# A change to a kernel

A Trainium2 kernel in Tile for eight cores. Each change is traced through the code before it is run; then its result is given, and at the end why.

## The inputs

From the reference program:

~~~python
kernel_name = 'mk_adaln_d1_jaxref_r4_e1bc7a'
_drawn_inputs = setup_float32
def setup_float32(seed: int=0):
    np.random.seed(seed)
    _w = jnp.asarray
    def _L0_attn_setup():
        import jax, jax.numpy as jnp
        import numpy as np
        B, S, HID = (4, 256, 256)
        H, D = (16, 64)
        NEG_INF = -10000000000.0
        def rope_alternate(inputs, position, min_timescale=1.0, max_timescale=10000.0):
            d = inputs.shape[-1]
            half = d // 2
            fraction = 2.0 * jnp.arange(half, dtype=jnp.float32) / d
            timescale = min_timescale * (max_timescale / min_timescale) ** fraction
            sinusoid = position[:, :, None, None] / timescale
            sin, cos = (jnp.sin(sinusoid), jnp.cos(sinusoid))
            first, second = jnp.split(inputs, 2, axis=-1)
            return jnp.concatenate([(first * cos - second * sin).astype(inputs.dtype), (second * cos + first * sin).astype(inputs.dtype)], axis=-1)
        key = jax.random.key(0)
        k1, k2, k3 = jax.random.split(key, 3)
        x = jax.random.normal(k1, (B, S, HID), dtype=jnp.float32)
        wqkv = jax.random.normal(k2, (HID, 3 * H * D), dtype=jnp.float32) * (1.0 / np.sqrt(HID))
        wo = jax.random.normal(k3, (H * D, HID), dtype=jnp.float32) * (1.0 / np.sqrt(H * D))
        return {'x': x, 'wqkv': wqkv, 'wo': wo}
    _L0_attn_in = _L0_attn_setup()
    def _L0_ffn_setup():
        import jax, jax.numpy as jnp
        import numpy as np
        NUM_EXPERTS = 8
        HIDDEN = 256
        FFN = 1024
        BATCH = 2
        SEQ = 512
        key = jax.random.key(0)
        k_x, k_g, k_u, k_d = jax.random.split(key, 4)
        scale_in = 1.0 / np.sqrt(HIDDEN)
        scale_mid = 1.0 / np.sqrt(FFN)
        return {'hidden_states': jax.random.normal(k_x, (BATCH, SEQ, HIDDEN), dtype=jnp.float32), 'Wg': jax.random.normal(k_g, (NUM_EXPERTS, HIDDEN, FFN), dtype=jnp.float32) * scale_in, 'Wu': jax.random.normal(k_u, (NUM_EXPERTS, HIDDEN, FFN), dtype=jnp.float32) * scale_in, 'Wd': jax.random.normal(k_d, (NUM_EXPERTS, FFN, HIDDEN), dtype=jnp.float32) * scale_mid}
    _L0_ffn_in = _L0_ffn_setup()
    _L0_c = _w((lambda *s: np.random.randn(*s).astype(np.float32) * 0.05)(8, 256))
    _L0_wmod = _w((lambda *s: np.random.randn(*s).astype(np.float32) * 0.05)(256, 6 * 256) * 256 ** (-0.5))
    _d = {'L0_attn_x': _L0_attn_in['x'], 'L0_attn_wqkv': _L0_attn_in['wqkv'], 'L0_attn_wo': _L0_attn_in['wo'], 'L0_ffn_Wg': _L0_ffn_in['Wg'], 'L0_ffn_Wu': _L0_ffn_in['Wu'], 'L0_ffn_Wd': _L0_ffn_in['Wd'], 'L0_c': _L0_c, 'L0_wmod': _L0_wmod}
    _x0 = _d['L0_attn_x']
    _d['L0_attn_x'] = jax.random.normal(jax.random.fold_in(jax.random.key(0), 1), (8, 512, 256), dtype=_x0.dtype)
    del _x0
    return _d
def setup_float32(seed=0):
    import zlib
    import numpy as np
    out = dict(_drawn_inputs(seed))
    spreads = {}
    factors = {}
    for name, (base, spread) in spreads.items():
        noise = np.random.default_rng([zlib.crc32(name.encode()), seed]).standard_normal(out[name].shape)
        drawn = base * np.exp(spread * noise) if base else spread * noise
        out[name] = jnp.asarray(drawn.astype(out[name].dtype))
    for name, factor in factors.items():
        out[name] = (out[name] * factor).astype(out[name].dtype)
    return out
def setup_inputs():
    return {k: jnp.asarray(v).astype(jnp.bfloat16) for k, v in setup_float32(0).items()}
~~~

## The kernel

This version passes the check below.

~~~python
import contextlib
import numpy as np
import ml_dtypes
import concourse.bass as bass
import concourse.tile as tile
from concourse import mybir
BF16 = mybir.dt.bfloat16
F32 = mybir.dt.float32
ALU = mybir.AluOpType
ACTF = mybir.ActivationFunctionType
P = 128
S = 512
NB = 4
HID = 256
KC = 2
H = 16
D = 64
FQ = H * D
E = 8
FFN = 1024
FT = FFN // P
EPS = 1e-5
def input_shard_spec():
    b = ("core_a", "core_b", "hbm")
    return {"L0_attn_x": (b, None, None), "L0_c": (b, None)}
def _rope_tables():
    half = D // 2
    fraction = 2.0 * np.arange(half, dtype=np.float64) / D
    timescale = 10000.0**fraction
    ang = np.arange(S, dtype=np.float64)[None, :] / timescale[:, None]
    cos, sin = np.cos(ang), np.sin(ang)
    ct = np.concatenate([cos] * 4, axis=0)
    st = np.concatenate([sin] * 4, axis=0)
    t = np.stack([ct, st, -st], axis=1).reshape(P, 3, 2, S // 2)
    return np.ascontiguousarray(t.transpose(0, 2, 1, 3)).reshape(P, 3 * S).astype(ml_dtypes.bfloat16)
class DstSplit:
    def __init__(self, halves):
        self.halves = halves
    def __getitem__(self, key):
        p, k, cols = key
        n = S // 2
        a = cols.start // n
        return self.halves[a][p, k, cols.start - a * n : cols.stop - a * n]
def kernel(tc, ins, outs):
    nc = tc.nc
    x_d, wqkv_d, wo_d = ins["L0_attn_x"], ins["L0_attn_wqkv"], ins["L0_attn_wo"]
    wg_d, wu_d, wd_d = ins["L0_ffn_Wg"], ins["L0_ffn_Wu"], ins["L0_ffn_Wd"]
    c_d, wmod_d = ins["L0_c"], ins["L0_wmod"]
    out = outs[0]
    rope_d = nc.inline_tensor(_rope_tables(), name="rope_tables")
    with contextlib.ExitStack() as stack:
        stack.enter_context(tc.manual_schedule())
        cp = stack.enter_context(tc.sbuf_pool(name="const", bufs=1))
        ps = stack.enter_context(tc.psum_pool(name="ps", bufs=1))
        def bank(tag, shape, dtype, bufs=1):
            return ps.tile(shape, dtype, name=tag, tag=tag, bufs=bufs)
        x_sb = cp.tile([P, NB, HID], BF16, name="x_sb")
        c_sb = cp.tile([P, KC], BF16, name="c_sb")
        wmod_sb = cp.tile([P, KC, 6 * HID], BF16, name="wmod_sb", tag="W6")
        wqkv_sb = cp.tile([P, KC, 3 * FQ], BF16, name="wqkv_sb", tag="W12")
        rope_sb = cp.tile([P, 2, 3, S // 2], BF16, name="rope_sb")
        wo_sb = cp.tile([P, FT, HID], BF16, name="wo_sb")
        def load_x(eng, hb):
            eng.dma_start(out=x_sb[:, 2 * hb : 2 * hb + 2], in_=x_d[0, hb * 256 : (hb + 1) * 256].rearrange("(i p) d -> p i d", p=P))
        def load_wmod(eng, lo, hi):
            eng.dma_start(out=wmod_sb[:, :, lo:hi], in_=wmod_d[:, lo:hi].rearrange("(k p) f -> p k f", p=P))
        def load_wqkv(eng, lo, hi):
            eng.dma_start(out=wqkv_sb[:, :, lo:hi], in_=wqkv_d[:, lo:hi].rearrange("(k p) f -> p k f", p=P))
        def load_rope(a):
            nc.sync.dma_start(out=rope_sb[:, a], in_=rope_d[:, a * 3 * S // 2 : (a + 1) * 3 * S // 2].rearrange("p (t s) -> p t s", t=3))
        load_x(nc.sync, 0)
        nc.scalar.dma_start(out=c_sb[:], in_=c_d[0].rearrange("(k p) -> p k", p=P))
        load_wmod(nc.sync, 0, 512)
        load_wqkv(nc.sync, FQ, FQ + S)
        load_wqkv(nc.sync, 0, S)
        load_rope(0)
        load_wqkv(nc.sync, FQ + S, 2 * FQ)
        load_wqkv(nc.sync, S, FQ)
        load_x(nc.sync, 1)
        load_wqkv(nc.sync, 2 * FQ, 3 * FQ)
        load_wmod(nc.sync, 512, 1536)
        load_rope(1)
        nc.sync.dma_start(out=wo_sb[:], in_=wo_d.rearrange("(k p) f -> p k f", p=P))
        wg_sb = [cp.tile([P, KC, FFN], BF16, name=f"wg{e}") for e in range(E)]
        wu_sb = [cp.tile([P, KC, FFN], BF16, name=f"wu{e}") for e in range(E)]
        wd_sb = [cp.tile([P, FT, HID], BF16, name=f"wd{e}") for e in range(E)]
        def load_expert(e, what):
            dst, src = ((wg_sb, wg_d), (wu_sb, wu_d), (wd_sb, wd_d))[what]
            nc.sync.dma_start(out=dst[e][:], in_=src[e].rearrange("(k p) f -> p k f", p=P))
        for what in range(3):
            load_expert(0, what)
        wsrc = cp.tile([P, S], BF16, name="wsrc", tag="M1")
        nc.vector.memset(wsrc[:], 0.0)
        ident = cp.tile([P, P], BF16, name="ident")
        nc.gpsimd.memset(ident[:], 0.0)
        nc.gpsimd.affine_select(out=ident[:], in_=ident[:], compare_op=ALU.not_equal, fill=1.0, base=0, pattern=[[-1, P]], channel_multiplier=1)
        mask = cp.tile([P, S], BF16, name="mask")
        nc.gpsimd.memset(mask[:], 0.0)
        nc.gpsimd.affine_select(out=mask[:, S - P : S], in_=mask[:, S - P : S], compare_op=ALU.is_ge, fill=-8e10, base=0, pattern=[[-1, P]], channel_multiplier=1)
        mhalf = cp.tile([P, NB], F32, name="mhalf")
        nc.gpsimd.memset(mhalf[:], -0.5)
        wk = stack.enter_context(tc.sbuf_pool(name="work", bufs=2))
        st = cp.tile([P, NB, 6], F32, name="st")
        mv = cp.tile([P, 2, NB, 2], F32, name="mv")
        rs = cp.tile([P, 2, NB], F32, name="rs")
        def layer_norm_T(src, blocks, dstT, which):
            layer_norm_stats(src, blocks, which)
            layer_norm_apply(src, blocks, dstT, which)
        def layer_norm_stats(src, blocks, which):
            b0, b1 = blocks[0], blocks[-1] + 1
            for b in blocks:
                sb = wk.tile([P, 6], F32, name="bst", tag="bst")
                nc.vector.bn_stats(sb[:], src[:, b, :])
                nc.vector.bn_aggr(mv[:, which, b, :], sb[:])
            nc.gpsimd.tensor_scalar(rs[:, which, b0:b1], in0=mv[:, which, b0:b1, 1], scalar1=EPS, scalar2=None, op0=ALU.add)
            nc.gpsimd.tensor_tensor(rs[:, which, b0:b1], in0=rs[:, which, b0:b1], in1=mhalf[:, b0:b1], op=ALU.pow)
        def layer_norm_x(src, b, which, tag="mx"):
            xn = wk.tile([P, HID], BF16, name="xn")
            nc.vector.tensor_scalar(xn[:], in0=src[:, b, :], scalar1=mv[:, which, b, 0:1], scalar2=rs[:, which, b : b + 1], op0=ALU.subtract, op1=ALU.mult)
            tp = bank(tag, [P, KC, P], BF16)
            for k in range(KC):
                nc.tensor.transpose(tp[:, k, :], xn[:, k * P : (k + 1) * P], ident[:])
            return tp
        def layer_norm_affine(tp, b, dstT, which):
            for k in range(KC):
                nc.scalar.activation(dstT[:, k, b * P : (b + 1) * P], tp[:, k, :], ACTF.Identity, scale=modT[which][:, 2 + k : 3 + k], bias=modT[which][:, k : k + 1])
        def layer_norm_apply(src, blocks, dstT, which):
            for b in blocks:
                layer_norm_affine(layer_norm_x(src, b, which), b, dstT, which)
        HS = S // 2
        qT = [cp.tile([P, H // 4, 2, HS], BF16, name=f"qT{a}") for a in range(2)]
        kT = [cp.tile([P, H // 4, 2, HS], BF16, name=f"kT{a}") for a in range(2)]
        v_sb = [cp.tile([P, H, D + 1], BF16, name=f"v{b}", tag=f"v{b}") for b in range(NB)]
        for b in range(NB):
            nc.gpsimd.memset(v_sb[b][:, :, D : D + 1], 1.0)
        hT = [cp.tile([P, KC, HS], BF16, name=f"hT{a}") for a in range(2)]
        h2T = [cp.tile([P, KC, HS], BF16, name=f"h2T{a}") for a in range(2)]
        x1 = [cp.tile([P, HID], F32, name=f"x1{b}") for b in range(NB)]
        def qk_unit(a, which, tg, dve_add=False):
            dst, base = ((kT[a], FQ), (qT[a], 0))[which]
            A = bank("g", [P, 2, HS], F32, 2)
            for s_ in range(2):
                c0 = base + (2 * tg + s_) * P
                for k in range(KC):
                    nc.tensor.matmul(A[:, s_, :], lhsT=wperm[:, k, c0 : c0 + P], rhs=hT[a][:, k, :], start=(k == 0), stop=(k == KC - 1))
            a_sb = wk.tile([P, 2, HS], BF16, name="a_sb", tag="hh", bufs=4)
            nc.scalar.copy(a_sb[:], A[:])
            t1 = wk.tile([P, 2, HS], BF16, name="t1", tag="s")
            t2 = wk.tile([P, 2, HS], BF16, name="t2", tag="u_sb")
            nc.vector.tensor_tensor(t1[:], in0=a_sb[:], in1=rope_sb[:, a, 0, :].unsqueeze(1).to_broadcast([P, 2, HS]), op=ALU.mult)
            nc.vector.tensor_tensor(t2[:], in0=a_sb[:], in1=rope_sb[:, a, 1:3, :], op=ALU.mult)
            (nc.vector if dve_add else nc.gpsimd).tensor_tensor(dst[:, tg, :, :], in0=t1[:], in1=t2[:, ::-1, :], op=ALU.add)
        def v_unit(b, hh):
            a = b // 2
            vp = bank("g", [P, S], F32, 2)
            for k in range(KC):
                nc.tensor.matmul(vp[:], lhsT=hT[a][:, k, (b % 2) * P : (b % 2 + 1) * P], rhs=wqkv_sb[:, k, 2 * FQ + hh * S : 2 * FQ + (hh + 1) * S], start=(k == 0), stop=(k == KC - 1))
            eng = nc.scalar.copy if (b + hh) % 2 else nc.vector.tensor_copy
            eng(v_sb[b][:, hh * 8 : (hh + 1) * 8, :D], vp[:].rearrange("p (h d) -> p h d", d=D))
        GH = 4
        class Attn:
            def __init__(self, i, wide):
                self.i, self.W = i, (i + 1) * P
                self.wide = wide
                self.nmax = wk.tile([P, H], F32, name="nmax")
                self.rc = wk.tile([P, H], F32, name="rc")
                self.cx = wk.tile([P, H, D], BF16, name="cx", bufs=1)
                self.lgs, self.mls, self.pTs = {}, {}, {}
                self.mxn = 0
            def mx(self, shape, dtype):
                self.mxn += 1
                return bank("acc" if self.wide and self.mxn % 2 else "mx", shape, dtype)
            def lg(self, p):
                i, W = self.i, self.W
                if self.wide and p % 2:
                    banks = [bank("u", [P, S], F32, 2) for _ in range(2)]
                else:
                    banks = [bank(f"lg{o}", [P, S], F32) for o in range(2)]
                tg, j0 = p // 2, (p % 2) * 2
                for half in range((i + 2) // 2):
                    c0, c1 = half * HS, min(W, (half + 1) * HS)
                    for s_ in range(2):
                        for o in range(2):
                            r0 = (j0 + o) * 32
                            nc.tensor.matmul(banks[o][:, c0:c1], lhsT=qT[i // 2][r0 : r0 + 32, tg, s_, (i % 2) * P : (i % 2 + 1) * P], rhs=kT[half][r0 : r0 + 32, tg, s_, : c1 - c0], start=(s_ == 0), stop=(s_ == 1), tile_position=(r0, 0))
                self.lgs[p] = banks
            def ttr(self, p):
                W = self.W
                for o, lg in enumerate(self.lgs.pop(p)):
                    h = 2 * p + o
                    ml = wk.tile([P, S], F32, name="ml")
                    nc.vector.tensor_tensor_reduce(out=ml[:, :W], in0=lg[:, :W], in1=mask[:, S - W : S], scale=-0.125, scalar=3.0e38, op0=ALU.add, op1=ALU.min, accum_out=self.nmax[:, h : h + 1])
                    self.mls[h] = ml
            def ex(self, p):
                i, W = self.i, self.W
                if p % 2 == 0:
                    self.pr = wk.tile([P, GH, W], BF16, name="pr", tag="pr")
                for o in range(2):
                    h = 2 * p + o
                    nc.scalar.activation(self.pr[:, h % GH, :], self.mls.pop(h)[:, :W], ACTF.Exp, scale=-1.0, bias=self.nmax[:, h : h + 1])
                if p % 2:
                    pT = wk.tile([P, GH * (i + 1), P], BF16, name="pT", tag="t" if self.wide and p % 4 == 1 else "pT")
                    nc.sync.dma_start_transpose(pT[:], self.pr[:].rearrange("p g w -> p (g w)"))
                    next_load(self, p)
                    self.pTs[p // 2] = pT
            def pv(self, g):
                i, pT = self.i, self.pTs.pop(g)
                cps = self.mx([P, GH, D + 1], F32)
                for j in range(GH):
                    h = g * GH + j
                    for kb in range(i + 1):
                        nc.tensor.matmul(cps[:, j, :], lhsT=pT[:, j * (i + 1) + kb, :], rhs=v_sb[kb][:, h, :], start=(kb == 0), stop=(kb == i))
                sl = slice(g * GH, (g + 1) * GH)
                nc.vector.reciprocal(self.rc[:, sl], cps[:, :, D])
                nc.vector.tensor_tensor(self.cx[:, sl, :], in0=cps[:, :, :D], in1=self.rc[:, sl].unsqueeze(2).to_broadcast([P, GH, D]), op=ALU.mult)
            def ctp(self):
                cxf = self.cx[:].rearrange("p h d -> p (h d)")
                ctp = self.mx([P, FT, P], BF16)
                for k in range(FT):
                    nc.tensor.transpose(ctp[:, k, :], cxf[:, k * P : (k + 1) * P], ident[:])
                self.cxT = wk.tile([P, FT, P], BF16, name="cxT", bufs=1)
                nc.scalar.copy(self.cxT[:, : FT // 2], ctp[:, : FT // 2])
                nc.scalar.copy(self.cxT[:, FT // 2 :], ctp[:, FT // 2 :])
            def wo(self):
                i = self.i
                wop = self.mx([P, HID], F32)
                for k in range(FT):
                    nc.tensor.matmul(wop[:], lhsT=self.cxT[:, k, :], rhs=wo_sb[:, k, :], start=(k == 0), stop=(k == FT - 1))
                tmp = wk.tile([P, HID], F32, name="tmp", tag="tmp", bufs=1)
                nc.vector.tensor_tensor(tmp[:], in0=wop[:], in1=gates[:, 0, :], op=ALU.mult)
                nc.vector.tensor_tensor(x1[i][:], in0=tmp[:], in1=x_sb[:, i, :], op=ALU.add)
                layer_norm_stats(X1(), [i], 1)
        class X1:
            def __getitem__(self, key):
                return x1[key[1]][:, :]
        LAG = 2
        class Ffn:
            def __init__(self, a, acc):
                self.a, self.acc = a, acc
                self.pairs = [(e, f) for e in range(E) for f in range(0, FT, 2)]
                self.hh = {}
            def up(self, n):
                e, f = self.pairs[n]
                g = bank("g", [P, 2, HS], F32, 2)
                u = bank("u", [P, 2, HS], F32, 2)
                for dstp, w in ((g, wg_sb[e]), (u, wu_sb[e])):
                    for j in range(2):
                        for k in range(KC):
                            nc.tensor.matmul(dstp[:, j, :], lhsT=w[:, k, (f + j) * P : (f + j + 1) * P], rhs=h2T[self.a][:, k, :], start=(k == 0), stop=(k == KC - 1))
                self.g, self.u = g, u
                self.t = wk.tile([P, 2, HS], F32, name="t")
                nc.scalar.activation(self.t[:], g[:], ACTF.Tanh, scale=0.5)
            def gate(self, n, pool_h):
                s = wk.tile([P, 2, HS], BF16, name="s")
                hh = wk.tile([P, 2, HS], BF16, name="hh", bufs=4)
                if pool_h:
                    u_sb = wk.tile([P, 2, HS], BF16, name="u_sb")
                    nc.scalar.copy(u_sb[:], self.u[:])
                nc.vector.scalar_tensor_tensor(s[:], in0=self.t[:], scalar=1.0, in1=self.g[:], op0=ALU.add, op1=ALU.mult)
                if pool_h:
                    nc.gpsimd.tensor_tensor(hh[:], in0=s[:], in1=u_sb[:], op=ALU.mult)
                else:
                    nc.vector.tensor_tensor(hh[:], in0=s[:], in1=self.u[:], op=ALU.mult)
                self.hh[n] = hh
            def down(self, n):
                if n < 0:
                    return
                e, f = self.pairs[n]
                hh = self.hh.pop(n)
                for j in range(2):
                    for b in range(2):
                        nc.tensor.matmul(self.acc[:, b, :], lhsT=hh[:, j, b * P : (b + 1) * P], rhs=wd_sb[e][:, f + j, :], start=(n == 0 and j == 0 and b == 0), stop=(n == len(self.pairs) - 1 and j == 1), skip_group_check=True)
        def finish(a, acc):
            mine = cp.tile([P, 2, HID], BF16, name=f"mine{a}", tag=f"M{a}")
            for b in range(2):
                tmp = wk.tile([P, HID], F32, name="tmp2", tag="tmp", bufs=1)
                nc.vector.tensor_tensor(tmp[:], in0=acc[:, b, :], in1=gates[:, 1, :], op=ALU.mult)
                nc.vector.tensor_tensor(mine[:, b, :], in0=tmp[:], in1=x1[2 * a + b][:], op=ALU.add)
            every = cp.tile([P, 8, 2 * HID], BF16, name=f"every{a}", tag=("W12", "W8")[a])
            with tc.collective(replica_groups=[list(range(8))], shared_outs=[every[:]], sems=1) as cc:
                (recv,) = cc.sems
                inc = cc.remote_dma_broadcast_einops(every[:], mine[:].rearrange("p b d -> p (b d)"), remote_sem=recv, repeat="R p f -> S p R f")
                cc.wait_inc(recv, inc, acquire=[every[:]])
            for r in range(8):
                nc.sync.dma_start(out=out[r, a * HS : (a + 1) * HS].rearrange("(i p) d -> p i d", p=P), in_=every[:, r, :].rearrange("p (i d) -> p i d", i=2))
        warm = bank("acc", [P, S], F32)
        def warm_up(n):
            for _ in range(n):
                nc.tensor.matmul(warm[:], lhsT=wsrc[:, :P], rhs=wsrc[:], start=True, stop=True)
        warm_up(8)
        layer_norm_stats(x_sb, [0, 1], 0)
        sc = cp.tile([P, KC], BF16, name="sc")
        scb = cp.tile([P, 2, KC, P], BF16, name="scb", tag="M0")
        modT = [cp.tile([P, 4], F32, name=f"modT{j}") for j in range(2)]
        gates = cp.tile([P, 2, HID], F32, name="gates")
        if True:
            th = wk.tile([P, KC], F32, name="th", bufs=1)
            nc.scalar.activation(th[:], c_sb[:], ACTF.Tanh, scale=0.5)
            tw = wk.tile([P, KC], F32, name="tw", bufs=1)
            nc.vector.scalar_tensor_tensor(tw[:], in0=th[:], scalar=1.0, in1=c_sb[:], op0=ALU.add, op1=ALU.mult)
            nc.vector.tensor_scalar(sc[:], in0=tw[:], scalar1=0.5, scalar2=None, op0=ALU.mult)
            lo = wk.tile([P, KC], F32, name="lo", bufs=1)
            nc.vector.scalar_tensor_tensor(lo[:], in0=tw[:], scalar=0.5, in1=sc[:], op0=ALU.mult, op1=ALU.subtract)
            nc.vector.tensor_copy(scb[:, 0], sc[:].unsqueeze(2).to_broadcast([P, KC, P]))
            nc.vector.tensor_copy(scb[:, 1], lo[:].unsqueeze(2).to_broadcast([P, KC, P]))
        def mod_columns(j0, vecs):
            mp = bank("mx", [P, 4], F32)
            for j, vec in enumerate(vecs):
                for hh in range(KC):
                    for k in range(KC):
                        nc.tensor.matmul(mp[:, 2 * j + hh : 2 * j + hh + 1], lhsT=wmod_sb[:, k, vec * HID + hh * P : vec * HID + hh * P + P], rhs=sc[:, k : k + 1], start=(k == 0), stop=(k == KC - 1))
            m = modT[j0 // 4]
            nc.vector.tensor_copy(m[:, 0:2], mp[:, 0:2])
            nc.vector.tensor_scalar(m[:, 2:4], in0=mp[:, 2:4], scalar1=1.0, scalar2=None, op0=ALU.add)
        tps = [layer_norm_x(x_sb, b, 0, f"lg{b}") for b in range(2)]
        mod_columns(0, (0, 1))
        warm_up(5)
        wperm = cp.tile([P, KC, 2 * FQ], BF16, name="wperm", tag="W8")
        def build_wperm(base, hf):
            c0 = base + hf * S
            for k in range(KC):
                src = wqkv_sb[:, k, c0 : c0 + S].rearrange("p (g j s c) -> p s g j c", g=2, j=4, s=2)
                dst = wperm[:, k, c0 : c0 + S].rearrange("p (g s j c) -> p s g j c", g=2, s=2, j=4)
                for s_ in range(2):
                    nc.vector.tensor_copy(dst[:, s_], src[:, s_])
        def gate_mm(j):
            vec = (2, 5)[j]
            gp = bank("g", [P, HID], F32, 2)
            for q in range(2):
                for k in range(KC):
                    nc.tensor.matmul(gp[:], lhsT=scb[:, q, k, :], rhs=wmod_sb[:, k, vec * HID : (vec + 1) * HID], start=(q == 0 and k == 0), stop=(q == 1 and k == KC - 1))
            nc.scalar.copy(gates[:, j, :], gp[:])
        def gate_fix(j):
            g_ = gates[:, j, :]
            sg = wk.tile([P, HID], F32, name="sg", tag="tmp", bufs=1)
            ab = wk.tile([P, HID], F32, name="ab", tag="cxT", bufs=1)
            nc.gpsimd.tensor_scalar(sg[:], in0=g_, scalar1=0.0, scalar2=2.0, op0=ALU.is_ge, op1=ALU.mult)
            nc.gpsimd.tensor_scalar(sg[:], in0=sg[:], scalar1=-1.0, scalar2=None, op0=ALU.add)
            nc.gpsimd.tensor_tensor(ab[:], in0=sg[:], in1=g_, op=ALU.mult)
            nc.gpsimd.tensor_scalar(ab[:], in0=ab[:], scalar1=0.25, scalar2=(1.0 if j == 0 else 0.5), op0=ALU.max, op1=ALU.mult)
            nc.gpsimd.tensor_tensor(g_, in0=sg[:], in1=ab[:], op=ALU.mult)
        loads = [(e, w) for e in range(1, E) for w in range(3)]
        def next_load(at, p):
            n = (1, 1, 2, 2)[at.i]
            if at.i == 1 and p > 3:
                n = 0
            for _ in range(n):
                if loads:
                    load_expert(*loads.pop(0))
        build_wperm(FQ, 0)
        build_wperm(0, 0)
        for b in range(2):
            layer_norm_affine(tps[b], b, DstSplit(hT), 0)
        K, Q = 0, 1
        qk_unit(0, K, 0, True)
        qk_unit(0, Q, 0)
        build_wperm(FQ, 1)
        build_wperm(0, 1)
        qk_unit(0, K, 1, True)
        qk_unit(0, Q, 1)
        qk_unit(0, K, 2, True)
        qk_unit(0, Q, 2)
        at0, at1 = Attn(0, True), Attn(1, True)
        seq = {}
        def at_idx(n, *fns):
            seq.setdefault(n, []).extend(fns)
        at_idx(0, lambda: qk_unit(0, K, 3, True))
        at_idx(1, lambda: qk_unit(0, Q, 3))
        at_idx(2, lambda: v_unit(0, 0), lambda: v_unit(0, 1))
        at_idx(3, lambda: v_unit(1, 0))
        at_idx(4, lambda: v_unit(1, 1), lambda: at0.pv(0))
        at_idx(5, lambda: mod_columns(4, (3, 4)), lambda: layer_norm_stats(x_sb, [2, 3], 0))
        at_idx(6, lambda: at0.pv(1), lambda: gate_mm(0), lambda: gate_fix(0))
        at_idx(8, lambda: at0.pv(2))
        at_idx(9, lambda: layer_norm_apply(x_sb, [2], DstSplit(hT), 0))
        at_idx(10, lambda: at0.pv(3))
        at_idx(11, at0.ctp, lambda: layer_norm_apply(x_sb, [3], DstSplit(hT), 0))
        at_idx(12, at0.wo)
        at_idx(13, lambda: at1.pv(0), lambda: qk_unit(1, K, 0))
        at_idx(14, lambda: layer_norm_apply(X1(), [0], DstSplit(h2T), 1))
        at_idx(15, lambda: at1.pv(1), lambda: qk_unit(1, Q, 0), lambda: qk_unit(1, K, 1))
        for n in range(16):
            at, p = (at0, at1)[n // 8], n % 8
            at.lg(p)
            at.ttr(p)
            at.ex(p)
            for fn in seq.get(n, []):
                fn()
        at1.pv(2)
        qk_unit(1, Q, 1)
        v_unit(2, 0)
        at1.pv(3)
        v_unit(2, 1)
        qk_unit(1, K, 2)
        at1.ctp()
        qk_unit(1, Q, 2)
        v_unit(3, 0)
        at1.wo()
        qk_unit(1, K, 3)
        v_unit(3, 1)
        layer_norm_apply(X1(), [1], DstSplit(h2T), 1)
        qk_unit(1, Q, 3)
        acc = bank("acc", [P, 2, HID], F32)
        fa = Ffn(0, acc)
        at2 = Attn(2, False)
        at3 = Attn(3, False)
        NP = len(fa.pairs)
        front, back = {}, {}
        def at_slot(d, n, fn):
            d.setdefault(n, []).append(fn)
        steps = []
        for at in (at2, at3):
            for p in range(8):
                steps.append((at, p))
        for m, (at, p) in enumerate(steps):
            n = int(m * 26 / 16)
            at_slot(back, n, lambda at=at, p=p: (at.lg(p), at.ttr(p)))
            at_slot(front, n + 1, lambda at=at, p=p: at.ex(p))
            if p % 2:
                at_slot(back, n + 4, lambda at=at, p=p: at.pv(p // 2))
            if p == 7:
                at_slot(back, n + 5, at.ctp)
                at_slot(back, n + 6, at.wo)
        at_slot(back, 25, lambda: layer_norm_apply(X1(), [2], DstSplit(h2T), 1))
        for n in range(NP):
            fa.up(n)
            for fn in front.pop(n, []):
                fn()
            fa.gate(n, n % 4 != 3)
            fa.down(n - LAG)
            for fn in back.pop(n, []):
                fn()
        for n in range(NP - LAG, NP):
            fa.down(n)
        for d in (front, back):
            for n in sorted(d):
                for fn in d[n]:
                    fn()
        layer_norm_apply(X1(), [3], DstSplit(h2T), 1)
        acc_a, acc = acc, bank("lg0", [P, 2, HID], F32)
        fb = Ffn(1, acc)
        gate_mm(1)
        gate_fix(1)
        for n in range(NP):
            fb.up(n)
            fb.gate(n, False)
            fb.down(n - LAG)
            if n == 6:
                finish(0, acc_a)
        for n in range(NP - LAG, NP):
            fb.down(n)
        finish(1, acc)
~~~

## The check

Each version is built for the chip and then run in the instruction-level simulator with its race detector on. The run must end, and the outputs must be finite and agree with the reference within bounds. A version can fail by a data race, a semaphore race, a deadlock, NaN or inf, wrong values, a read of memory that it has not written, or a refusal by the build. The simulator fills memory that was never written with NaN and refuses most reads of bytes that still belong to an earlier tile. Tile gives a tile its slot at its first write; tiles of one tag take their slots in the order in which the code first writes them, while other ready work may be reordered; a deadlock over slots is found when the kernel is built.

## Change 1, to the kernel above

~~~diff
--- before.py
+++ after.py
@@ -145,11 +145,13 @@
                     nc.tensor.matmul(A[:, s_, :], lhsT=wperm[:, k, c0 : c0 + P], rhs=hT[a][:, k, :], start=(k == 0), stop=(k == KC - 1))
             a_sb = wk.tile([P, 2, HS], BF16, name="a_sb", tag="hh", bufs=4)
             nc.scalar.copy(a_sb[:], A[:])
-            t1 = wk.tile([P, 2, HS], BF16, name="t1", tag="s")
-            t2 = wk.tile([P, 2, HS], BF16, name="t2", tag="u_sb")
-            nc.vector.tensor_tensor(t1[:], in0=a_sb[:], in1=rope_sb[:, a, 0, :].unsqueeze(1).to_broadcast([P, 2, HS]), op=ALU.mult)
-            nc.vector.tensor_tensor(t2[:], in0=a_sb[:], in1=rope_sb[:, a, 1:3, :], op=ALU.mult)
-            (nc.vector if dve_add else nc.gpsimd).tensor_tensor(dst[:, tg, :, :], in0=t1[:], in1=t2[:, ::-1, :], op=ALU.add)
+            def rope():
+                t1 = wk.tile([P, 2, HS], BF16, name="t1", tag="s")
+                t2 = wk.tile([P, 2, HS], BF16, name="t2", tag="u_sb")
+                nc.vector.tensor_tensor(t1[:], in0=a_sb[:], in1=rope_sb[:, a, 0, :].unsqueeze(1).to_broadcast([P, 2, HS]), op=ALU.mult)
+                nc.vector.tensor_tensor(t2[:], in0=a_sb[:], in1=rope_sb[:, a, 1:3, :], op=ALU.mult)
+                (nc.vector if dve_add else nc.gpsimd).tensor_tensor(dst[:, tg, :, :], in0=t1[:], in1=t2[:, ::-1, :], op=ALU.add)
+            return rope
         def v_unit(b, hh):
             a = b // 2
             vp = bank("g", [P, S], F32, 2)
@@ -165,11 +167,9 @@
                 self.nmax = wk.tile([P, H], F32, name="nmax")
                 self.rc = wk.tile([P, H], F32, name="rc")
                 self.cx = wk.tile([P, H, D], BF16, name="cx", bufs=1)
-                self.lgs, self.mls, self.pTs = {}, {}, {}
-                self.mxn = 0
+                self.lgs, self.mls, self.pTs, self.cps = {}, {}, {}, {}
             def mx(self, shape, dtype):
-                self.mxn += 1
-                return bank("acc" if self.wide and self.mxn % 2 else "mx", shape, dtype)
+                return bank("acc" if self.wide and shape[1] == GH else "mx", shape, dtype)
             def lg(self, p):
                 i, W = self.i, self.W
                 if self.wide and p % 2:
@@ -186,11 +186,15 @@
                 self.lgs[p] = banks
             def ttr(self, p):
                 W = self.W
+                if self.wide:
+                    pair = wk.tile([P, 2, HS], F32, name="mlp", tag="ml")
+                    tiles = [pair[:, o, :] for o in range(2)]
+                else:
+                    tiles = [wk.tile([P, S], F32, name="ml", tag="ml") for o in range(2)]
                 for o, lg in enumerate(self.lgs.pop(p)):
                     h = 2 * p + o
-                    ml = wk.tile([P, S], F32, name="ml")
-                    nc.vector.tensor_tensor_reduce(out=ml[:, :W], in0=lg[:, :W], in1=mask[:, S - W : S], scale=-0.125, scalar=3.0e38, op0=ALU.add, op1=ALU.min, accum_out=self.nmax[:, h : h + 1])
-                    self.mls[h] = ml
+                    nc.vector.tensor_tensor_reduce(out=tiles[o][:, :W], in0=lg[:, :W], in1=mask[:, S - W : S], scale=-0.125, scalar=3.0e38, op0=ALU.add, op1=ALU.min, accum_out=self.nmax[:, h : h + 1])
+                    self.mls[h] = tiles[o]
             def ex(self, p):
                 i, W = self.i, self.W
                 if p % 2 == 0:
@@ -210,6 +214,9 @@
                     h = g * GH + j
                     for kb in range(i + 1):
                         nc.tensor.matmul(cps[:, j, :], lhsT=pT[:, j * (i + 1) + kb, :], rhs=v_sb[kb][:, h, :], start=(kb == 0), stop=(kb == i))
+                self.cps[g] = cps
+            def cxn(self, g):
+                cps = self.cps.pop(g)
                 sl = slice(g * GH, (g + 1) * GH)
                 nc.vector.reciprocal(self.rc[:, sl], cps[:, :, D])
                 nc.vector.tensor_tensor(self.cx[:, sl, :], in0=cps[:, :, :D], in1=self.rc[:, sl].unsqueeze(2).to_broadcast([P, GH, D]), op=ALU.mult)
@@ -226,6 +233,9 @@
                 wop = self.mx([P, HID], F32)
                 for k in range(FT):
                     nc.tensor.matmul(wop[:], lhsT=self.cxT[:, k, :], rhs=wo_sb[:, k, :], start=(k == 0), stop=(k == FT - 1))
+                self.wop = wop
+            def res(self):
+                i, wop = self.i, self.wop
                 tmp = wk.tile([P, HID], F32, name="tmp", tag="tmp", bufs=1)
                 nc.vector.tensor_tensor(tmp[:], in0=wop[:], in1=gates[:, 0, :], op=ALU.mult)
                 nc.vector.tensor_tensor(x1[i][:], in0=tmp[:], in1=x_sb[:, i, :], op=ALU.add)
@@ -316,13 +326,13 @@
         mod_columns(0, (0, 1))
         warm_up(5)
         wperm = cp.tile([P, KC, 2 * FQ], BF16, name="wperm", tag="W8")
-        def build_wperm(base, hf):
+        def build_wperm(base, hf, eng):
             c0 = base + hf * S
             for k in range(KC):
                 src = wqkv_sb[:, k, c0 : c0 + S].rearrange("p (g j s c) -> p s g j c", g=2, j=4, s=2)
                 dst = wperm[:, k, c0 : c0 + S].rearrange("p (g s j c) -> p s g j c", g=2, s=2, j=4)
                 for s_ in range(2):
-                    nc.vector.tensor_copy(dst[:, s_], src[:, s_])
+                    eng.tensor_copy(dst[:, s_], src[:, s_])
         def gate_mm(j):
             vec = (2, 5)[j]
             gp = bank("g", [P, HID], F32, 2)
@@ -347,59 +357,88 @@
             for _ in range(n):
                 if loads:
                     load_expert(*loads.pop(0))
-        build_wperm(FQ, 0)
-        build_wperm(0, 0)
+        build_wperm(FQ, 0, nc.vector)
+        build_wperm(0, 0, nc.vector)
+        build_wperm(FQ, 1, nc.gpsimd)
+        build_wperm(0, 1, nc.gpsimd)
         for b in range(2):
             layer_norm_affine(tps[b], b, DstSplit(hT), 0)
         K, Q = 0, 1
-        qk_unit(0, K, 0, True)
-        qk_unit(0, Q, 0)
-        build_wperm(FQ, 1)
-        build_wperm(0, 1)
-        qk_unit(0, K, 1, True)
-        qk_unit(0, Q, 1)
-        qk_unit(0, K, 2, True)
-        qk_unit(0, Q, 2)
+        pend = []
+        def unit(a, which, tg, dve_add=False):
+            pend.append(qk_unit(a, which, tg, dve_add))
+        def flush(n=1):
+            for _ in range(n):
+                if pend:
+                    pend.pop(0)()
         at0, at1 = Attn(0, True), Attn(1, True)
+        ats = [(at0, p) for p in range(8)] + [(at1, p) for p in range(8)]
+        def lg_idx(n):
+            if n < 16:
+                ats[n][0].lg(ats[n][1])
+        unit(0, K, 0, True)
+        unit(0, Q, 0, True)
+        flush()
+        unit(0, K, 1)
+        flush()
+        unit(0, Q, 1)
+        flush()
+        lg_idx(0)
+        unit(0, K, 2, True)
+        flush()
+        lg_idx(1)
+        unit(0, Q, 2)
         seq = {}
         def at_idx(n, *fns):
             seq.setdefault(n, []).extend(fns)
-        at_idx(0, lambda: qk_unit(0, K, 3, True))
-        at_idx(1, lambda: qk_unit(0, Q, 3))
-        at_idx(2, lambda: v_unit(0, 0), lambda: v_unit(0, 1))
-        at_idx(3, lambda: v_unit(1, 0))
-        at_idx(4, lambda: v_unit(1, 1), lambda: at0.pv(0))
-        at_idx(5, lambda: mod_columns(4, (3, 4)), lambda: layer_norm_stats(x_sb, [2, 3], 0))
-        at_idx(6, lambda: at0.pv(1), lambda: gate_mm(0), lambda: gate_fix(0))
-        at_idx(8, lambda: at0.pv(2))
-        at_idx(9, lambda: layer_norm_apply(x_sb, [2], DstSplit(hT), 0))
-        at_idx(10, lambda: at0.pv(3))
-        at_idx(11, at0.ctp, lambda: layer_norm_apply(x_sb, [3], DstSplit(hT), 0))
-        at_idx(12, at0.wo)
-        at_idx(13, lambda: at1.pv(0), lambda: qk_unit(1, K, 0))
-        at_idx(14, lambda: layer_norm_apply(X1(), [0], DstSplit(h2T), 1))
-        at_idx(15, lambda: at1.pv(1), lambda: qk_unit(1, Q, 0), lambda: qk_unit(1, K, 1))
+        at_idx(0, lambda: unit(0, K, 3, True), flush)
+        at_idx(1, lambda: unit(0, Q, 3), flush)
+        at_idx(2, lambda: v_unit(0, 0), flush)
+        at_idx(3, lambda: v_unit(0, 1), flush)
+        at_idx(4, lambda: v_unit(1, 0))
+        at_idx(5, lambda: v_unit(1, 1), lambda: at0.pv(0), lambda: layer_norm_stats(x_sb, [2, 3], 0))
+        at_idx(6, lambda: at0.cxn(0), lambda: gate_mm(0), lambda: gate_fix(0))
+        at_idx(7, lambda: at0.pv(1), lambda: mod_columns(4, (3, 4)))
+        at_idx(8, lambda: at0.cxn(1))
+        at_idx(9, lambda: at0.pv(2), lambda: layer_norm_apply(x_sb, [2], DstSplit(hT), 0))
+        at_idx(10, lambda: at0.cxn(2))
+        at_idx(11, lambda: at0.pv(3), lambda: layer_norm_apply(x_sb, [3], DstSplit(hT), 0))
+        at_idx(12, lambda: at0.cxn(3), lambda: unit(1, K, 0))
+        at_idx(13, lambda: at0.ctp(), lambda: at1.pv(0), flush)
+        at_idx(14, lambda: at0.wo(), lambda: at1.cxn(0), lambda: unit(1, Q, 0))
+        at_idx(15, lambda: at0.res(), lambda: at1.pv(1), flush)
         for n in range(16):
-            at, p = (at0, at1)[n // 8], n % 8
-            at.lg(p)
+            at, p = ats[n]
             at.ttr(p)
+            lg_idx(n + 2)
             at.ex(p)
             for fn in seq.get(n, []):
                 fn()
+        at1.cxn(1)
+        unit(1, K, 1)
+        layer_norm_apply(X1(), [0], DstSplit(h2T), 1)
+        unit(1, Q, 1)
+        flush()
         at1.pv(2)
-        qk_unit(1, Q, 1)
         v_unit(2, 0)
+        flush()
+        at1.cxn(2)
+        unit(1, K, 2)
+        v_unit(2, 1)
         at1.pv(3)
-        v_unit(2, 1)
-        qk_unit(1, K, 2)
+        at1.cxn(3)
+        unit(1, Q, 2)
         at1.ctp()
-        qk_unit(1, Q, 2)
+        flush()
         v_unit(3, 0)
         at1.wo()
-        qk_unit(1, K, 3)
+        at1.res()
+        unit(1, K, 3)
+        flush()
         v_unit(3, 1)
         layer_norm_apply(X1(), [1], DstSplit(h2T), 1)
-        qk_unit(1, Q, 3)
+        unit(1, Q, 3)
+        flush(2)
         acc = bank("acc", [P, 2, HID], F32)
         fa = Ffn(0, acc)
         at2 = Attn(2, False)
@@ -417,10 +456,10 @@
             at_slot(back, n, lambda at=at, p=p: (at.lg(p), at.ttr(p)))
             at_slot(front, n + 1, lambda at=at, p=p: at.ex(p))
             if p % 2:
-                at_slot(back, n + 4, lambda at=at, p=p: at.pv(p // 2))
+                at_slot(back, n + 4, lambda at=at, p=p: (at.pv(p // 2), at.cxn(p // 2)))
             if p == 7:
                 at_slot(back, n + 5, at.ctp)
-                at_slot(back, n + 6, at.wo)
+                at_slot(back, n + 6, lambda at=at: (at.wo(), at.res()))
         at_slot(back, 25, lambda: layer_norm_apply(X1(), [2], DstSplit(h2T), 1))
         for n in range(NP):
             fa.up(n)
~~~

### Trace

1. Hunks in order.
   - `qk_unit` now returns a closure `rope`, which allocates `t1` (tag "s") and `t2` ("u_sb"). `a_sb` (tag "hh", 4 slots) stays alive until the closure runs.
   - `Attn.mx` picks bank "acc" or "mx" by `shape[1] == GH`.
   - `ttr` on wide blocks puts both heads of a pair in one tile of tag "ml".
   - `pv` is split into `pv` and `cxn`; `wo` into `wo` and `res`.
   - `build_wperm` takes an engine; the second halves go to gpsimd.
   - The prologue is reordered: queue `pend`, `flush`, and `lg` issued two steps ahead.
   - For blocks 2 and 3, `cxn` and `res` are called right after `pv` and `wo`.

2. Is each rope written before the `lg` that reads it?
   - In the prologue, K0 and Q0 are queued and the first flush runs K0. K1 is queued and the flush runs Q0. Q1 is queued and the flush runs K1. `lg_idx(0)` has tg = 0, so K0 and Q0 exist. K2 is queued and the flush runs Q1. `lg_idx(1)` again has tg = 0. Q2 is queued, leaving [K2, Q2].
   - n=0: `lg(2)`, tg 1, with K1 and Q1 done; then K3 is queued and K2 flushed. n=1: `lg(3)`; then Q3 is queued and Q2 flushed. n=2: `lg(4)`, tg 2, with K2 and Q2 done; the flush runs K3. n=3: `lg(5)`; the flush runs Q3. n=4: `lg(6)`, tg 3, with both done. n=6 issues `at1.lg(0)`, which needs only `qT[0]` and `kT[0]`, both complete.
   - Every read follows its write in code order, so the dependency is tracked.

3. Half 1 ropes. `unit(1, K, 0)` at n=12 reads all of `hT[1]`; blocks 2 and 3 were applied at n=9 and n=11. The remaining order is K0 flushed at 13, Q0 at 15, then K1, Q1, K2, Q2, and `flush(2)` runs K3 and Q3. The queue is empty before `Attn(2)` starts. The closures bind `a`, `tg`, `dst`, `a_sb` and `dve_add` as locals of each `qk_unit` call, so there is no late-binding mix-up.

4. Can deferred ropes exhaust "hh" or "g"? The queue holds at most two entries after each flush and three momentarily (n=0 and n=1), against 4 slots. "g" is freed by `nc.scalar.copy(a_sb[:], A[:])`, which is not deferred. `t1` and `t2` are allocated and first written inside the closure, in closure order, and released by its add. No slot wait points at later work.

5. Lookahead banks. Even p uses lg0/lg1 and odd p the two "u" slots. `lg_idx(n + 2)` has the parity of n and comes after `at.ttr(p)` for n, which reads those banks. On PE, `lg(2)` waits for `ttr(0)`, which needs only `lg(0)`. The last trips n=14 and 15 issue nothing. Initial lg0/lg1 contents, `tps`, are read by `layer_norm_affine` before `lg_idx(0)`. Hence no cycle.

6. Bank "acc". Only `pv` has `shape[1] == 4`; `ctp` has FT = 8 and `wo` has 256, so both use "mx". The sequence is pv0 at n=5, cxn0 at 6; pv1 7, cxn1 8; pv2 9, cxn2 10; pv3 11, cxn3 12; at1 pv0 13, cxn0 14; pv1 15, cxn1 just after the loop; then pv2/cxn2 and pv3/cxn3. Each reader precedes the next writer, and the FFN `acc` comes last. A tile is 4*65*4 = 1040 bytes, inside a bank of 2048 per the Trainium skill's PSUM page.

7. Bank "mx". mod_columns at 7, layer norm at 9 and 11, `at0.ctp` at 13 with its two copies, `at0.wo` at 14. Does anything take "mx" before `res` reads `wop`? At 14 the remaining calls are cxn and a qk unit ("g"); at 15 `res` comes first. The later `layer_norm_apply(X1(), [0], ...)` follows. at1: `ctp`, then `wo`, then `res` directly. This closes.

8. `cx` has `bufs=1`, a possible slot cycle between at0 and at1. at0's last reader is `ctp` at n=13; at1's first write is `cxn(0)` at n=14. at0's four cxn writes finish at 12. `cxT` is read at 14 and rewritten by at1's `ctp` later; `ab` shares that tag but its use at n=6 precedes both. "tmp" holds `sg` at 6, then `tmp` at 15. All of these are ordered.

9. pT slots. "t" takes at0 g0 at n=1, g2 at 5, at1 g0 at 9 (needs pv0, done at 5), at1 g2 at 13 (needs pv2 at 9). "pT" takes g1 at 3, g3 at 7, at1 g1 at 11 (needs pv1 at 7), at1 g3 at 15 (needs pv3 at 11). V data: v(0,0) at n=2, v(0,1) at 3, v(1,0) at 4, v(1,1) at 5. at0.pv(0) at 5 needs the first, at0.pv(2) at 9 the second, at1.pv(0) at 13 the rest.

10. "ml": `[P, 2, HS]` F32 is 2048 bytes, the same as `[P, S]` F32. W is 128 or 256, so `tiles[o][:, :W]` fits in HS = 256 and the heads do not overlap. `ex` reads exactly the written columns. Two slots hold pairs n and n+1; pair n+2 comes after `ex(n)`. Narrow blocks still write two tiles in order.

11. `wperm`. The gpsimd copies write columns FQ+512..2047 and 512..1023, disjoint from the vector halves; tg 0 and 1 read half 0, tg 2 and 3 half 1. Operands are bf16 SBUF with three free dimensions, and the Trainium skill's GPSIMD page lists `tensor_copy` among that engine's operations. The copies wait only on loads already queued, and the K1 add queues behind them without feeding them. The cross-engine read by PE is through a tracked tile.

12. Other moved reads. `modT[1]` is made at n=7 and first used after the loop. `gates[:, 0]` is fixed at n=6 and read at 15. Stats for blocks 2 and 3 at n=5 precede n=9. `res` writes `x1[0]` and its stats before the X1 layer norm.

13. The riskiest accesses are `lg` issued two steps early and the single `cx` slot. The first is closed by `at.ttr(p)` standing before `lg_idx(n + 2)` together with the flush order, the second by `at0.ctp()` at 13 before `at1.cxn(0)` at 14. No fault is left standing; the forecast is a pass.

Verdict before the run: it passes the check (chance of passing: 90 in 100).

### Result

The version passed the check.

## Why change 1 passed

A near version deadlocked:

~~~text
concourse.bass_interp.DeadlockException: Deadlock detected!
Tile mx_533 (needed by I-534, InstMatmult from kernel.py::323) is waiting for a slot of tag 'mx' (without tag= or offset=, a tile's tag is its name) of pool 'ps' (bufs=1); all of that tag's slots are held by mx_528.
If the tiles on a line above must be live at the same time, raise bufs= for their tag or give some of them another tag.
Core 0, ins I-535, InstMatmult from kernel.py::323 deadlocked waiting for instruction I-534, InstMatmult from kernel.py::323 to start in instruction I-535
[cut]
~~~

From that version to this one:

~~~diff
--- before.py
+++ after.py
@@ -169,8 +169,6 @@
                 self.cx = wk.tile([P, H, D], BF16, name="cx", bufs=1)
                 self.lgs, self.mls, self.pTs, self.cps = {}, {}, {}, {}
-                self.mxn = 0
             def mx(self, shape, dtype):
-                self.mxn += 1
-                return bank("acc" if self.wide and self.mxn % 2 else "mx", shape, dtype)
+                return bank("acc" if self.wide and shape[1] == GH else "mx", shape, dtype)
             def lg(self, p):
                 i, W = self.i, self.W
~~~

The weak point is PSUM tag "mx", which has one slot. Splitting `pv` from `cxn` lets the `cps` tile live from one index to the next. At n=7 the list is `lambda: at0.pv(1), lambda: mod_columns(4, (3, 4))`, and the reader `at0.cxn(1)` stands at n=8.

The line that keeps this right is `return bank("acc" if self.wide and shape[1] == GH else "mx", shape, dtype)`. Of the tiles that `Attn.mx` makes, only those of `pv` have `shape[1]` of 4, so every wide `cps` goes to "acc", and "mx" is free for `mod_columns` and the layer norms.

The near version alternated by `self.mxn % 2`, so `pv(0)` took "acc" and `pv(1)` took "mx". `mod_columns` then asked for "mx" while `cps` still held it. Its matmul waits for `cxn(1)`, yet on the Vector engine its own `tensor_copy` out of `mp` stands in the code ahead of `cxn(1)`. The message shows a matmul needing `mx_533` with the only slot held by `mx_528`. Counted from the hunk headers, line 323 of the near version is the matmul in `mod_columns`. The four numbers between the two tiles match the four matmuls of `at0.pv(1)`, so `mx_528` is its `cps`.

The deciding rule: a tag's tiles take their slots in the code's order of first write, so where the tag has one slot and `tc.manual_schedule()` keeps each engine's instructions in the order written, the held slot must be released by work that does not wait behind the new tile.

On a chip. No chip run of this version is shown, and a pass in the simulator leaves that open.

The trace in hindsight. The forecast was right. Steps 6 and 7 decided it: only `pv` has `shape[1] == 4`, so its tiles use "acc", and the list of "mx" users leaves every reader ahead of the next writer. Recounted: `pv` at 5, 7, 9, 11, 13, 15 and `cxn` at 6, 8, 10, 12, 14, then after the loop; 4*65*4 = 1040 bytes; the queue peaks at three.

One detail of step 9 is false: `at1.pv(0)` reads heads 0 to 3 only, so of the remaining V data it needs v(1,0), and v(1,1) is first needed by `at1.pv(2)` after the loop; the order holds either way. Step 13 ranks the early `lg` and the `cx` slot as riskiest, whereas the near run broke on "mx", which steps 6 and 7 had already closed. The pass settles the slot doubts of steps 4, 5, 8, 9 and 10. No step rested on left-out lines.

To carry over. When a change moves a PSUM tile's reader to a later step, list every other user of that one-slot tag between the write and the moved reader. Where the tag is picked by a call counter, recount which calls now land on it.
